# A change to a kernel

A Trainium2 kernel in raw Bass. Each change is traced through the code before it is run; then its result is given, and at the end why.

## The inputs

From the reference program:

~~~python
kernel_name = 'mk_rec_standalone_d1_rec_r8_9e02f9'
_drawn_inputs = setup_inputs
def setup_inputs(seed: int=0):
    np.random.seed(seed)
    _w = jnp.asarray
    def _rec_inputs():
        import jax
        import jax.numpy as jnp
        _rk = jax.random.key(seed)
        r_input_data = jax.random.uniform(jax.random.fold_in(_rk, 1), (512, 12500), jnp.float32, 0.0, 1)
        return r_input_data
    r_input_data = _rec_inputs()
    def _L0_rec_setup():
        import jax, jax.numpy as jnp
        import numpy as np
        B, N_DIMS, EMBED_DIM = (1024, 12500, 16)
        H1, H2 = (128, 64)
        def _xavier(key, shape):
            fan_in, fan_out = (shape[-1], shape[-2] if len(shape) > 1 else shape[-1])
            lim = jnp.sqrt(6.0 / (fan_in + fan_out)).astype(jnp.float32)
            return jax.random.uniform(key, shape, jnp.float32, -lim, lim)
        key = jax.random.key(seed)
        ks = jax.random.split(key, 9)
        input_data = jax.random.uniform(ks[0], (B, N_DIMS), jnp.float32)
        W_lin = _xavier(ks[1], (1, N_DIMS))
        b_lin = jnp.zeros((1,), jnp.float32)
        factors = _xavier(ks[2], (N_DIMS, EMBED_DIM))
        W1 = _xavier(ks[3], (H1, EMBED_DIM))
        b1 = jnp.zeros((H1,), jnp.float32)
        W2 = _xavier(ks[4], (H2, H1))
        b2 = jnp.zeros((H2,), jnp.float32)
        W3 = _xavier(ks[5], (1, H2))
        b3 = jnp.zeros((1,), jnp.float32)
        return {'input_data': input_data, 'W_lin': W_lin, 'b_lin': b_lin, 'factors': factors, 'W1': W1, 'b1': b1, 'W2': W2, 'b2': b2, 'W3': W3, 'b3': b3}
    _L0_rec_all = _L0_rec_setup()
    _L0_rec_in = {k: v for k, v in _L0_rec_all.items() if k in ('W_lin', 'b_lin', 'factors', 'W1', 'b1', 'W2', 'b2', 'W3', 'b3')}
    del _L0_rec_all
    return {'r_input_data': r_input_data, 'L0_rec_W_lin': _L0_rec_in['W_lin'], 'L0_rec_b_lin': _L0_rec_in['b_lin'], 'L0_rec_factors': _L0_rec_in['factors'], 'L0_rec_W1': _L0_rec_in['W1'], 'L0_rec_b1': _L0_rec_in['b1'], 'L0_rec_W2': _L0_rec_in['W2'], 'L0_rec_b2': _L0_rec_in['b2'], 'L0_rec_W3': _L0_rec_in['W3'], 'L0_rec_b3': _L0_rec_in['b3']}
def setup_inputs(seed=0):
    import zlib
    import numpy as np
    out = dict(_drawn_inputs(seed))
    spreads = {'L0_rec_b1': (0.0, 0.8), 'L0_rec_b2': (0.0, 2.0)}
    factors = {'L0_rec_W2': 4.205,
     'r_input_data': 3.761,
     'L0_rec_W_lin': 8.0,
     'L0_rec_factors': 4.932,
     'L0_rec_W1': 7.117}
    for name, (base, spread) in spreads.items():
        noise = np.random.default_rng([zlib.crc32(name.encode()), seed]).standard_normal(out[name].shape)
        drawn = base * np.exp(spread * noise) if base else spread * noise
        out[name] = jnp.asarray(drawn.astype(out[name].dtype))
    for name, factor in factors.items():
        out[name] = (out[name] * factor).astype(out[name].dtype)
    return out
~~~

## The kernel

This version passes the check below.

~~~python
from contextlib import ExitStack
import concourse.bass as bass
from concourse import mybir
F32 = mybir.dt.float32
BF16 = mybir.dt.bfloat16
ALU = mybir.AluOpType
ACT = mybir.ActivationFunctionType
AX_X = mybir.AxisListType.X
P = 128
B = 512
D = 12500
E = 16
H1, H2 = 128, 64
QUAD = 32
TILES = P // QUAD
BLOCK = B // TILES
HALF = B // 2
CHUNKS = -(-D // P)
W = E + 1
ROWS = W + 1
GROUP = TILES
GW = GROUP * W
XW = GROUP * B
ROW = XW + GW
STRIDE = -(-ROW // P) * P
RING = 4
LAPS = 6
GROUPS = LAPS * RING
HEAD = 2
ENDS = 4
assert (GROUPS - 1) * GROUP + HEAD + ENDS == CHUNKS
SHARE = XW * 5 // 8
EARLY = RING - 1
C_W1 = 0
C_W2 = C_W1 + H1
C_W3 = C_W2 + H2
C_B2 = C_W3 + 2
C_SUMS = C_B2 + 1
C_A = C_SUMS + 2
C_B = C_A + 1
C_PAIR = C_B + 1
C_ONE = C_PAIR + TILES
C_ALL = C_ONE + 1
FIRST = HEAD * B + GW + ENDS * W
END_W = (RING - 1) * STRIDE + ROW
SPACE = -(-(END_W + ENDS * W) // P) * P
ONE_LIN, ONE = 30, 31
def build(nc, groups, first, ends, params, out):
    with ExitStack() as ctx:
        def sb(name, shape, dt=F32):
            return ctx.enter_context(nc.sbuf_tensor(name, shape, dt))
        def psum(name, shape):
            return ctx.enter_context(nc.psum_tensor(name, shape, F32))
        def sem(name):
            return ctx.enter_context(nc.semaphore(name))
        fsqe = sb("fsqe", [P, ENDS, E])
        ge = sb("ge", [P, QUAD])
        xw = sb("xw", [P, SPACE])
        xe = sb("xe", [P, ENDS, B])
        sqe = sb("sqe", [P, ENDS, B])
        part = sb("part", [P, 2, B])
        sq = sb("sq", [P, RING, XW])
        fsq = sb("fsq", [P, RING, GROUP * E])
        gz = sb("gz", [P, RING, GROUP * ROWS])
        pick = sb("pick", [1, P], BF16)
        ones = sb("ones", [1, B], BF16)
        zeros = sb("zeros", [QUAD, B], BF16)
        warm = sb("warm", [P, 1])
        par = sb("par", [P, C_ALL])
        emb_sb = sb("emb_sb", [P, B])
        h1_sb = sb("h1_sb", [P, B])
        h2_sb = sb("h2_sb", [P, HALF])
        line = sb("line", [P, BLOCK])
        s2 = sb("s2", [P, BLOCK])
        sig = sb("sig", [P, BLOCK])
        y = sb("y", [P, BLOCK])
        emb = psum("emb", [P, B])
        h2 = psum("h2", [P, B])
        h1 = [psum(f"h1_{q}", [P, B]) for q in range(TILES)]
        sums = psum("sums", [P, B])
        fin = psum("fin", [P, B])
        loaded = [sem(f"loaded{r}") for r in range(RING)]
        par_loaded = sem("par_loaded")
        end_loaded = [sem(f"end_loaded{t}") for t in range(ENDS)]
        pick_cleared = sem("pick_cleared")
        inits_set = sem("inits_set")
        act_squared = sem("act_squared")
        dve_squared = sem("dve_squared")
        embedded = sem("embedded")
        squares_used = sem("squares_used")
        fsq_done = sem("fsq_done")
        g_done = sem("g_done")
        rest_zeroed = sem("rest_zeroed")
        end_fsq = sem("end_fsq")
        end_g = sem("end_g")
        end_squared = sem("end_squared")
        part_done = sem("part_done")
        ends_added = sem("ends_added")
        last_squared = sem("last_squared")
        emb_copied = [sem(f"emb_copied{q}") for q in range(TILES)]
        h1_done = sem("h1_done")
        h1_relu = [sem(f"h1_relu{q}") for q in range(TILES)]
        h2_done = sem("h2_done")
        h2_relu = sem("h2_relu")
        sums_done = sem("sums_done")
        line_done = sem("line_done")
        s2_done = sem("s2_done")
        fin_done = sem("fin_done")
        sig_done = sem("sig_done")
        y_done = sem("y_done")
        stored = sem("stored")
        def slot_row(r, a, b):
            at = (r - 1) % RING * STRIDE
            return xw[:, at + a:at + b]
        def factors(row):
            return row.rearrange("p (c k) -> p c k", k=W)[:, :, 0:E]
        def samples(r, a, b):
            return slot_row(r, a, b)
        end_weights = xw[:, END_W:END_W + ENDS * W]
        def quarter(q):
            return slice(q * BLOCK, (q + 1) * BLOCK)
        def squares_weights(r, c):
            return gz[:, r, c * ROWS:(c + 1) * ROWS]
        h2_bank = (h2, emb)
        def pair(k):
            return slice(k * BLOCK, (k + 1) * BLOCK)
        b2 = par[:, C_B2:C_B2 + 1]
        block = ctx.enter_context(nc.Block())
        @block.sync
        def _(sp):
            sp.dma_start(xw[:, END_W + ENDS * W - FIRST:END_W + ENDS * W], first).then_inc(loaded[0], 16)
            for n in range(1, GROUPS):
                if n >= RING:
                    sp.wait_ge(embedded, n - RING + 1)
                    sp.wait_ge(act_squared, n - RING + 2)
                    sp.wait_ge(dve_squared, n - RING + 2)
                sp.dma_start(slot_row(n % RING, 0, ROW), groups[n - 1, :, 0:ROW]).then_inc(loaded[n % RING], 16)
            for t in range(ENDS):
                sp.dma_start(xe[:, t, :], ends[t]).then_inc(end_loaded[t], 16)
            sp.dma_start(par[:, :], params).then_inc(par_loaded, 16)
            sp.wait_ge(y_done, 1)
            sp.dma_start(out.rearrange("(q b) -> q b", b=BLOCK), y[::QUAD, :]).then_inc(stored, 16)
            sp.wait_ge(stored, 16)
        @block.gpsimd
        def _(pool):
            nc.gpsimd.memset(samples(0, 0, XW - HEAD * B), 0.0).then_inc(rest_zeroed, 1)
            nc.gpsimd.memset(gz[:, EARLY, :], 0.0).then_inc(g_done, 1)
            nc.gpsimd.memset(gz[:, 0:EARLY, :], 0.0).then_inc(squares_used, EARLY)
            nc.gpsimd.memset(sq[:, RING - 1, SHARE:XW], 0.0).then_inc(dve_squared, 1)
        @block.scalar
        def _(act):
            nc.scalar.activation(warm[:, :], nc.const_aps.tensor(0.0, (P, 1), F32), ACT.Sigmoid)
            act.wait_ge(rest_zeroed, 1)
            act.wait_ge(act_squared, 1)
            with act.Fori(0, LAPS) as lap:
                for r in range(RING):
                    act.wait_ge(loaded[r], (lap + 1) * 16)
                    act.wait_ge(squares_used, lap * RING + r + 1)
                    nc.scalar.activation(sq[:, r, 0:SHARE], samples(r, 0, SHARE), ACT.Square).then_inc(act_squared, 1)
            for t in (1, 2):
                act.wait_ge(end_loaded[t], 16)
                nc.scalar.activation(sqe[:, t, :], xe[:, t, :], ACT.Square).then_inc(end_squared, 1)
            act.wait_ge(embedded, GROUPS + 1)
            for q in range(TILES):
                nc.scalar.copy(emb_sb[:, quarter(q)], emb[:, quarter(q)]).then_inc(emb_copied[q], 1)
            for q in (2, 3):
                act.wait_ge(h1_done, q + 1)
                nc.scalar.activation(h1_sb[:, quarter(q)], h1[q][:, 0:BLOCK], ACT.Relu).then_inc(h1_relu[q], 1)
            act.wait_ge(par_loaded, 16)
            for k in (0, 1):
                act.wait_ge(h2_done, 2 * k + 2)
                nc.scalar.activation(h2_sb[:, pair(k)], h2_bank[k][:, 0:BLOCK], ACT.Relu, bias=b2).then_inc(h2_relu, 1)
            act.wait_ge(fin_done, 1)
            nc.scalar.activation(sig[:, :], fin[:, 0:BLOCK], ACT.Sigmoid).then_inc(sig_done, 1)
        @block.vector
        def _(dve):
            def factor_squares(dst, f):
                return nc.vector.scalar_tensor_tensor(out=dst, in0=f, scalar=-0.5, in1=f, op0=ALU.mult, op1=ALU.mult)
            nc.vector.memset(zeros[:, :], 0.0).then_inc(inits_set, 1)
            nc.vector.memset(pick[:, :], 0.0).then_inc(pick_cleared, 1)
            nc.vector.memset(ones[:, :], 1.0).then_inc(inits_set, 1)
            dve.wait_ge(pick_cleared, 1)
            nc.vector.memset(pick[:, ONE_LIN:ONE + 1], 1.0).then_inc(inits_set, 1)
            nc.vector.memset(sq[:, RING - 1, 0:SHARE], 0.0).then_inc(act_squared, 1)
            dve.wait_ge(loaded[0], 16)
            factor_squares(fsqe[:, :, :], factors(end_weights)).then_inc(end_fsq, 1)
            dve.wait_ge(end_fsq, 1)
            nc.vector.tensor_reduce(ge[:, 0:ENDS], fsqe[:, :, :], AX_X, ALU.add).then_inc(end_g, 1)
            dve.wait_ge(rest_zeroed, 1)
            dve.wait_ge(g_done, 1)
            dve.wait_ge(dve_squared, 1)
            with dve.Fori(0, LAPS) as lap:
                for r in range(RING):
                    dve.wait_ge(loaded[r], (lap + 1) * 16)
                    dve.wait_ge(squares_used, lap * RING + r + 1)
                    slot = fsq[:, r, :].rearrange("p (c k) -> p c k", k=E)
                    factor_squares(slot, factors(slot_row(r, XW, ROW))).then_inc(fsq_done, 1)
                    dve.wait_ge(fsq_done, lap * RING + r + 1)
                    sums_at = gz[:, r, :].rearrange("p (c k) -> p c k", k=ROWS)[:, :, W]
                    nc.vector.tensor_reduce(sums_at, slot, AX_X, ALU.add).then_inc(g_done, 1)
                    x = samples(r, SHARE, XW)
                    nc.vector.tensor_tensor(sq[:, r, SHARE:XW], x, x, ALU.mult).then_inc(dve_squared, 1)
            def scaled(out, a, t, b, op):
                return nc.vector.scalar_tensor_tensor(out=out, in0=a, scalar=ge[:, t:t + 1], in1=b, op0=ALU.mult, op1=op)
            dve.wait_ge(end_loaded[0], 16)
            dve.wait_ge(end_g, 1)
            scaled(part[:, 0, :], xe[:, 0, :], 0, xe[:, 0, :], ALU.mult).then_inc(part_done, 1)
            dve.wait_ge(end_squared, 1)
            dve.wait_ge(part_done, 1)
            scaled(part[:, 1, :], sqe[:, 1, :], 1, part[:, 0, :], ALU.add).then_inc(ends_added, 1)
            dve.wait_ge(end_loaded[3], 16)
            scaled(sqe[:, 3, :], xe[:, 3, :], 3, xe[:, 3, :], ALU.mult).then_inc(last_squared, 1)
            for q in (0, 1):
                dve.wait_ge(h1_done, q + 1)
                nc.vector.tensor_scalar(h1_sb[:, quarter(q)], h1[q][:, 0:BLOCK], 0.0, None, ALU.max).then_inc(h1_relu[q], 1)
            dve.wait_ge(par_loaded, 16)
            dve.wait_ge(sums_done, 1)
            nc.vector.tensor_scalar(line[:, :], sums[:, 0:BLOCK], par[:, C_A:C_A + 1], par[:, C_B:C_B + 1],
                                    ALU.mult, ALU.add).then_inc(line_done, 1)
            dve.wait_ge(line_done, 1)
            nc.vector.tensor_tensor(s2[:, :], sums[:, 0:BLOCK], line[:, :], ALU.mult).then_inc(s2_done, 1)
            dve.wait_ge(sig_done, 1)
            nc.vector.tensor_scalar(y[:, :], sig[:, :], 5.0, 0.5, ALU.mult, ALU.add).then_inc(y_done, 1)
        @block.tensor
        def _(pe):
            def add(acc, weights, data):
                return nc.tensor.matmul(acc, weights, data, start=False, stop=True, skip_group_check=True)
            pe.wait_ge(inits_set, 3)
            for acc in (sums, fin):
                nc.tensor.matmul(acc[:, 0:BLOCK], zeros[:, 0:P], zeros[:, 0:BLOCK], start=True, stop=True)
            nc.tensor.matmul(emb[:, :], pick[:, :], ones[:, :], start=True, stop=True)
            def emb_products(r):
                for c in range(GROUP):
                    last = add(emb[QUAD * c:QUAD * c + W, :], slot_row(r, XW + c * W, XW + (c + 1) * W),
                               samples(r, c * B, (c + 1) * B))
                return last
            def square_products(r):
                for c in range(GROUP):
                    last = add(emb[QUAD * c:QUAD * c + ROWS, :], squares_weights(r, c), sq[:, r, c * B:(c + 1) * B])
                return last
            pe.wait_ge(rest_zeroed, 1)
            pe.wait_ge(squares_used, EARLY)
            with pe.Fori(0, LAPS) as lap:
                for r in range(RING):
                    pe.wait_ge(act_squared, lap * RING + r + 1)
                    pe.wait_ge(dve_squared, lap * RING + r + 1)
                    pe.wait_ge(g_done, lap * RING + r + 1)
                    square_products((r - 1) % RING).then_inc(squares_used, 1)
                    pe.wait_ge(loaded[r], (lap + 1) * 16)
                    emb_products(r).then_inc(embedded, 1)
            def by_quarters(acc, width, weights, data):
                for q in range(TILES):
                    last = add(acc[QUAD * q:QUAD * q + width, quarter(q)], weights, data[:, quarter(q)])
                return last
            def end_products(t):
                pe.wait_ge(end_loaded[t], 16)
                return by_quarters(emb, W, end_weights[:, t * W:(t + 1) * W], xe[:, t, :])
            def row_product(acc, weights, data, width=1):
                for q in range(TILES):
                    last = add(acc[QUAD * q:QUAD * q + width, 0:BLOCK], weights(q), data(q))
                return last
            def quarters(t):
                return lambda q: t[:, quarter(q)]
            def dense(acc, first, weights, units, data):
                for u in range(0, units, QUAD):
                    last = nc.tensor.matmul(acc[first + u:first + u + QUAD, 0:BLOCK],
                                            par[:, weights + u:weights + u + QUAD], data, start=True, stop=True)
                return last
            def first_layer(q):
                pe.wait_ge(emb_copied[q], 1)
                dense(h1[q], 0, C_W1, H1, emb_sb[:, quarter(q)]).then_inc(h1_done, 1)
            def second_layer(q):
                pe.wait_ge(h1_relu[q], 1)
                dense(h2_bank[q // 2], q % 2 * H2, C_W2, H2, h1_sb[:, quarter(q)]).then_inc(h2_done, 1)
            end_products(0)
            end_products(1)
            pe.wait_ge(act_squared, GROUPS + 1)
            pe.wait_ge(dve_squared, GROUPS + 1)
            pe.wait_ge(g_done, GROUPS + 1)
            square_products(RING - 1)
            end_products(2)
            end_products(3).then_inc(embedded, 1)
            pe.wait_ge(end_g, 1)
            pe.wait_ge(end_squared, 2)
            row_product(fin, lambda q: ge[:, 2:3], quarters(sqe[:, 2, :]))
            pe.wait_ge(par_loaded, 16)
            pe.wait_ge(ends_added, 1)
            row_product(fin, lambda q: par[:, C_ONE:C_ONE + 1], quarters(part[:, 1, :]))
            for q in range(TILES):
                first_layer(q)
            row_product(sums, lambda q: par[:, C_SUMS:C_SUMS + 2], quarters(emb_sb), 2).then_inc(sums_done, 1)
            for q in range(TILES):
                second_layer(q)
            pe.wait_ge(last_squared, 1)
            row_product(fin, lambda q: par[:, C_ONE:C_ONE + 1], quarters(sqe[:, 3, :]))
            pe.wait_ge(s2_done, 1)
            row_product(fin, lambda q: par[:, C_PAIR + q:C_PAIR + q + 1], lambda q: s2[:, :])
            pe.wait_ge(h2_relu, 2)
            row_product(fin, lambda q: par[:, C_W3 + q % 2:C_W3 + q % 2 + 1],
                        lambda q: h2_sb[:, pair(q // 2)]).then_inc(fin_done, 1)
def kernel(r_input_data, L0_rec_W_lin, L0_rec_b_lin, L0_rec_factors, L0_rec_W1, L0_rec_b1,
           L0_rec_W2, L0_rec_b2, L0_rec_W3, L0_rec_b3):
    import numpy as np
    import concourse.bacc as bacc
    from concourse.bass_utils import run_bass_kernel_spmd
    xt = np.asarray(r_input_data).T
    weights = np.concatenate([np.asarray(L0_rec_factors), np.asarray(L0_rec_W_lin).T], axis=1)
    looped = (GROUPS - 1) * GROUP * P
    full = looped + ENDS * P
    groups = np.zeros((GROUPS - 1, P, STRIDE), np.float32)
    groups[:, :, 0:XW] = xt[:looped].reshape(GROUPS - 1, GROUP, P, B).transpose(0, 2, 1, 3).reshape(GROUPS - 1, P, XW)
    groups[:, :, XW:ROW] = weights[:looped].reshape(GROUPS - 1, GROUP, P, W).transpose(0, 2, 1, 3).reshape(GROUPS - 1, P, GW)
    ends = np.ascontiguousarray(xt[looped:full]).reshape(ENDS, P, B)
    first = np.zeros((P, FIRST), np.float32)
    first[:, FIRST - ENDS * W:FIRST] = weights[looped:full].reshape(ENDS, P, W).transpose(1, 0, 2).reshape(P, ENDS * W)
    params = np.zeros((P, C_ALL), np.float32)
    for q in range(0, P, QUAD):
        params[q:q + E, C_W1:C_W1 + H1] = np.asarray(L0_rec_W1).T
        params[q:q + E, C_SUMS] = 1
        params[q + E:q + ROWS, C_SUMS + 1] = 1
        params[q, C_A] = 0.5
        params[q + 1, C_B] = 1
        params[q:q + 2, C_PAIR + q // QUAD] = 1
    params[ONE, C_W1:C_W1 + H1] = np.asarray(L0_rec_b1)
    params[:, C_W2:C_W2 + H2] = np.asarray(L0_rec_W2).T
    for h in range(2):
        params[h * H2:(h + 1) * H2, C_W3 + h] = np.asarray(L0_rec_W3)[0]
        params[h * H2:(h + 1) * H2, C_B2] = np.asarray(L0_rec_b2)
    params[ONE_LIN, C_SUMS + 1] = np.asarray(L0_rec_b_lin)[0]
    params[ONE, C_SUMS + 1] = np.asarray(L0_rec_b3)[0]
    params[:, C_ONE] = 1
    for c in range(HEAD):
        x, w = xt[full + c * P:full + (c + 1) * P], weights[full + c * P:full + (c + 1) * P]
        at = HEAD * B + (GROUP - HEAD + c) * W
        first[:len(x), c * B:(c + 1) * B] = x
        first[:len(x), at:at + W] = w
    nc = bacc.Bacc("TRN2", target_bir_lowering=False, num_devices=1)
    arrays = {"groups": groups, "first": first, "ends": ends, "params": params}
    args = [nc.dram_tensor(name, a.shape, F32, kind="ExternalInput").ap() for name, a in arrays.items()]
    args.append(nc.dram_tensor("out", (B,), F32, kind="ExternalOutput").ap())
    build(nc, *args)
    return run_bass_kernel_spmd(nc, [arrays], core_ids=[0]).results[0]["out"]
~~~

## The check

Each version is built for the chip and then run in the instruction-level simulator with its race detector on. The run must end, and the outputs must be finite and agree with the reference within bounds. A version can fail by a data race, a semaphore race, a deadlock, NaN or inf, wrong values, a read of memory that it has not written, or a refusal by the build. The simulator fills memory that was never written with NaN and refuses most reads of bytes that still belong to an earlier tile.

## Change 1, to the kernel above

~~~diff
--- before.py
+++ after.py
@@ -22,15 +22,16 @@
 GW = GROUP * W
 XW = GROUP * B
 ROW = XW + GW
-STRIDE = -(-ROW // P) * P
-RING = 4
-LAPS = 6
-GROUPS = LAPS * RING
+PAIR = 2 * ROW
+RING = 3
+LAPS = 4
+PAIRS = LAPS * RING
+GROUPS = 2 * PAIRS
 HEAD = 2
 ENDS = 4
 assert (GROUPS - 1) * GROUP + HEAD + ENDS == CHUNKS
 SHARE = XW * 5 // 8
-EARLY = RING - 1
+EARLY = 1
 C_W1 = 0
 C_W2 = C_W1 + H1
 C_W3 = C_W2 + H2
@@ -41,11 +42,10 @@
 C_PAIR = C_B + 1
 C_ONE = C_PAIR + TILES
 C_ALL = C_ONE + 1
-FIRST = HEAD * B + GW + ENDS * W
-END_W = (RING - 1) * STRIDE + ROW
-SPACE = -(-(END_W + ENDS * W) // P) * P
+FIRST = HEAD * B + GW + ROW + ENDS * W
+END_W = RING * PAIR
 ONE_LIN, ONE = 30, 31
-def build(nc, groups, first, ends, params, out):
+def build(nc, first, pairs, lasts, ends, params, out):
     with ExitStack() as ctx:
         def sb(name, shape, dt=F32):
             return ctx.enter_context(nc.sbuf_tensor(name, shape, dt))
@@ -55,13 +55,13 @@
             return ctx.enter_context(nc.semaphore(name))
         fsqe = sb("fsqe", [P, ENDS, E])
         ge = sb("ge", [P, QUAD])
-        xw = sb("xw", [P, SPACE])
+        xw = sb("xw", [P, END_W + ENDS * W])
         xe = sb("xe", [P, ENDS, B])
         sqe = sb("sqe", [P, ENDS, B])
         part = sb("part", [P, 2, B])
-        sq = sb("sq", [P, RING, XW])
-        fsq = sb("fsq", [P, RING, GROUP * E])
-        gz = sb("gz", [P, RING, GROUP * ROWS])
+        sq = sb("sq", [P, 2, XW])
+        fsq = sb("fsq", [P, 2, GROUP * E])
+        gz = sb("gz", [P, 2, GROUP * ROWS])
         pick = sb("pick", [1, P], BF16)
         ones = sb("ones", [1, B], BF16)
         zeros = sb("zeros", [QUAD, B], BF16)
@@ -80,6 +80,8 @@
         sums = psum("sums", [P, B])
         fin = psum("fin", [P, B])
         loaded = [sem(f"loaded{r}") for r in range(RING)]
+        last_loaded = sem("last_loaded")
+        seconds = sem("seconds")
         par_loaded = sem("par_loaded")
         end_loaded = [sem(f"end_loaded{t}") for t in range(ENDS)]
         pick_cleared = sem("pick_cleared")
@@ -109,32 +111,38 @@
         sig_done = sem("sig_done")
         y_done = sem("y_done")
         stored = sem("stored")
-        def slot_row(r, a, b):
-            at = (r - 1) % RING * STRIDE
+        def pair_row(r, a, b):
+            at = (r - 1) % RING * PAIR
             return xw[:, at + a:at + b]
+        def slot_row(g, a, b):
+            return pair_row(g // 2, g % 2 * ROW + a, g % 2 * ROW + b)
         def factors(row):
             return row.rearrange("p (c k) -> p c k", k=W)[:, :, 0:E]
-        def samples(r, a, b):
-            return slot_row(r, a, b)
         end_weights = xw[:, END_W:END_W + ENDS * W]
         def quarter(q):
             return slice(q * BLOCK, (q + 1) * BLOCK)
         def squares_weights(r, c):
             return gz[:, r, c * ROWS:(c + 1) * ROWS]
         h2_bank = (h2, emb)
-        def pair(k):
+        def couple(k):
             return slice(k * BLOCK, (k + 1) * BLOCK)
         b2 = par[:, C_B2:C_B2 + 1]
         block = ctx.enter_context(nc.Block())
         @block.sync
         def _(sp):
             sp.dma_start(xw[:, END_W + ENDS * W - FIRST:END_W + ENDS * W], first).then_inc(loaded[0], 16)
-            for n in range(1, GROUPS):
+            for n in range(1, PAIRS):
+                r = n % RING
                 if n >= RING:
-                    sp.wait_ge(embedded, n - RING + 1)
-                    sp.wait_ge(act_squared, n - RING + 2)
-                    sp.wait_ge(dve_squared, n - RING + 2)
-                sp.dma_start(slot_row(n % RING, 0, ROW), groups[n - 1, :, 0:ROW]).then_inc(loaded[n % RING], 16)
+                    used = 2 * (n - RING + 1)
+                    sp.wait_ge(embedded, used)
+                    sp.wait_ge(act_squared, used + 1)
+                    sp.wait_ge(dve_squared, used + 1)
+                if n < PAIRS - 1:
+                    sp.dma_start(pair_row(r, 0, PAIR), pairs[n - 1]).then_inc(loaded[r], 16)
+                else:
+                    sp.dma_start(pair_row(r, 0, ROW), lasts[0]).then_inc(loaded[r], 16)
+                    sp.dma_start(pair_row(r, ROW, PAIR), lasts[1]).then_inc(last_loaded, 16)
             for t in range(ENDS):
                 sp.dma_start(xe[:, t, :], ends[t]).then_inc(end_loaded[t], 16)
             sp.dma_start(par[:, :], params).then_inc(par_loaded, 16)
@@ -143,20 +151,28 @@
             sp.wait_ge(stored, 16)
         @block.gpsimd
         def _(pool):
-            nc.gpsimd.memset(samples(0, 0, XW - HEAD * B), 0.0).then_inc(rest_zeroed, 1)
-            nc.gpsimd.memset(gz[:, EARLY, :], 0.0).then_inc(g_done, 1)
-            nc.gpsimd.memset(gz[:, 0:EARLY, :], 0.0).then_inc(squares_used, EARLY)
-            nc.gpsimd.memset(sq[:, RING - 1, SHARE:XW], 0.0).then_inc(dve_squared, 1)
+            nc.gpsimd.memset(slot_row(0, 0, XW - HEAD * B), 0.0).then_inc(rest_zeroed, 1)
+            nc.gpsimd.memset(gz[:, 1, :], 0.0).then_inc(g_done, 1)
+            nc.gpsimd.memset(gz[:, 0, :], 0.0).then_inc(squares_used, EARLY)
+            nc.gpsimd.memset(sq[:, 1, SHARE:XW], 0.0).then_inc(dve_squared, 1)
+            for n in range(PAIRS - 1):
+                pool.wait_ge(loaded[n % RING], (n // RING + 1) * 16)
+                pool.sem_inc(seconds, 1)
+            pool.wait_ge(last_loaded, 16)
+            pool.sem_inc(seconds, 1)
         @block.scalar
         def _(act):
             nc.scalar.activation(warm[:, :], nc.const_aps.tensor(0.0, (P, 1), F32), ACT.Sigmoid)
             act.wait_ge(rest_zeroed, 1)
             act.wait_ge(act_squared, 1)
             with act.Fori(0, LAPS) as lap:
-                for r in range(RING):
-                    act.wait_ge(loaded[r], (lap + 1) * 16)
-                    act.wait_ge(squares_used, lap * RING + r + 1)
-                    nc.scalar.activation(sq[:, r, 0:SHARE], samples(r, 0, SHARE), ACT.Square).then_inc(act_squared, 1)
+                for g in range(2 * RING):
+                    if g % 2 == 0:
+                        act.wait_ge(loaded[g // 2], (lap + 1) * 16)
+                    else:
+                        act.wait_ge(seconds, lap * RING + g // 2 + 1)
+                    act.wait_ge(squares_used, lap * 2 * RING + g + 1)
+                    nc.scalar.activation(sq[:, g % 2, 0:SHARE], slot_row(g, 0, SHARE), ACT.Square).then_inc(act_squared, 1)
             for t in (1, 2):
                 act.wait_ge(end_loaded[t], 16)
                 nc.scalar.activation(sqe[:, t, :], xe[:, t, :], ACT.Square).then_inc(end_squared, 1)
@@ -169,7 +185,7 @@
             act.wait_ge(par_loaded, 16)
             for k in (0, 1):
                 act.wait_ge(h2_done, 2 * k + 2)
-                nc.scalar.activation(h2_sb[:, pair(k)], h2_bank[k][:, 0:BLOCK], ACT.Relu, bias=b2).then_inc(h2_relu, 1)
+                nc.scalar.activation(h2_sb[:, couple(k)], h2_bank[k][:, 0:BLOCK], ACT.Relu, bias=b2).then_inc(h2_relu, 1)
             act.wait_ge(fin_done, 1)
             nc.scalar.activation(sig[:, :], fin[:, 0:BLOCK], ACT.Sigmoid).then_inc(sig_done, 1)
         @block.vector
@@ -181,7 +197,7 @@
             nc.vector.memset(ones[:, :], 1.0).then_inc(inits_set, 1)
             dve.wait_ge(pick_cleared, 1)
             nc.vector.memset(pick[:, ONE_LIN:ONE + 1], 1.0).then_inc(inits_set, 1)
-            nc.vector.memset(sq[:, RING - 1, 0:SHARE], 0.0).then_inc(act_squared, 1)
+            nc.vector.memset(sq[:, 1, 0:SHARE], 0.0).then_inc(act_squared, 1)
             dve.wait_ge(loaded[0], 16)
             factor_squares(fsqe[:, :, :], factors(end_weights)).then_inc(end_fsq, 1)
             dve.wait_ge(end_fsq, 1)
@@ -190,16 +206,19 @@
             dve.wait_ge(g_done, 1)
             dve.wait_ge(dve_squared, 1)
             with dve.Fori(0, LAPS) as lap:
-                for r in range(RING):
-                    dve.wait_ge(loaded[r], (lap + 1) * 16)
-                    dve.wait_ge(squares_used, lap * RING + r + 1)
-                    slot = fsq[:, r, :].rearrange("p (c k) -> p c k", k=E)
-                    factor_squares(slot, factors(slot_row(r, XW, ROW))).then_inc(fsq_done, 1)
-                    dve.wait_ge(fsq_done, lap * RING + r + 1)
-                    sums_at = gz[:, r, :].rearrange("p (c k) -> p c k", k=ROWS)[:, :, W]
+                for g in range(2 * RING):
+                    if g % 2 == 0:
+                        dve.wait_ge(loaded[g // 2], (lap + 1) * 16)
+                    else:
+                        dve.wait_ge(seconds, lap * RING + g // 2 + 1)
+                    dve.wait_ge(squares_used, lap * 2 * RING + g + 1)
+                    slot = fsq[:, g % 2, :].rearrange("p (c k) -> p c k", k=E)
+                    factor_squares(slot, factors(slot_row(g, XW, ROW))).then_inc(fsq_done, 1)
+                    dve.wait_ge(fsq_done, lap * 2 * RING + g + 1)
+                    sums_at = gz[:, g % 2, :].rearrange("p (c k) -> p c k", k=ROWS)[:, :, W]
                     nc.vector.tensor_reduce(sums_at, slot, AX_X, ALU.add).then_inc(g_done, 1)
-                    x = samples(r, SHARE, XW)
-                    nc.vector.tensor_tensor(sq[:, r, SHARE:XW], x, x, ALU.mult).then_inc(dve_squared, 1)
+                    x = slot_row(g, SHARE, XW)
+                    nc.vector.tensor_tensor(sq[:, g % 2, SHARE:XW], x, x, ALU.mult).then_inc(dve_squared, 1)
             def scaled(out, a, t, b, op):
                 return nc.vector.scalar_tensor_tensor(out=out, in0=a, scalar=ge[:, t:t + 1], in1=b, op0=ALU.mult, op1=op)
             dve.wait_ge(end_loaded[0], 16)
@@ -229,25 +248,33 @@
             for acc in (sums, fin):
                 nc.tensor.matmul(acc[:, 0:BLOCK], zeros[:, 0:P], zeros[:, 0:BLOCK], start=True, stop=True)
             nc.tensor.matmul(emb[:, :], pick[:, :], ones[:, :], start=True, stop=True)
-            def emb_products(r):
+            def emb_products(r, g):
+                g += 2 * r
                 for c in range(GROUP):
-                    last = add(emb[QUAD * c:QUAD * c + W, :], slot_row(r, XW + c * W, XW + (c + 1) * W),
-                               samples(r, c * B, (c + 1) * B))
-                return last
-            def square_products(r):
+                    last = add(emb[QUAD * c:QUAD * c + W, :], slot_row(g, XW + c * W, XW + (c + 1) * W),
+                               slot_row(g, c * B, (c + 1) * B))
+                return last
+            def square_products(g):
                 for c in range(GROUP):
-                    last = add(emb[QUAD * c:QUAD * c + ROWS, :], squares_weights(r, c), sq[:, r, c * B:(c + 1) * B])
+                    last = add(emb[QUAD * c:QUAD * c + ROWS, :], squares_weights(g, c), sq[:, g, c * B:(c + 1) * B])
                 return last
             pe.wait_ge(rest_zeroed, 1)
             pe.wait_ge(squares_used, EARLY)
-            with pe.Fori(0, LAPS) as lap:
-                for r in range(RING):
-                    pe.wait_ge(act_squared, lap * RING + r + 1)
-                    pe.wait_ge(dve_squared, lap * RING + r + 1)
-                    pe.wait_ge(g_done, lap * RING + r + 1)
-                    square_products((r - 1) % RING).then_inc(squares_used, 1)
-                    pe.wait_ge(loaded[r], (lap + 1) * 16)
-                    emb_products(r).then_inc(embedded, 1)
+            with pe.Fori(0, LAPS) as lap, pe.Fori(0, RING) as turn:
+                for g in range(2):
+                    pair = lap * RING + turn
+                    pe.wait_ge(act_squared, pair * 2 + g + 1)
+                    pe.wait_ge(dve_squared, pair * 2 + g + 1)
+                    pe.wait_ge(g_done, pair * 2 + g + 1)
+                    square_products(1 - g).then_inc(squares_used, 1)
+                    if g == 1:
+                        pe.wait_ge(seconds, pair + 1)
+                    slot = pe.to_reg(turn)
+                    for r in range(RING):
+                        with pe.If_eq(slot, r):
+                            if g == 0:
+                                pe.wait_ge(loaded[r], (lap + 1) * 16)
+                            emb_products(r, g).then_inc(embedded, 1)
             def by_quarters(acc, width, weights, data):
                 for q in range(TILES):
                     last = add(acc[QUAD * q:QUAD * q + width, quarter(q)], weights, data[:, quarter(q)])
@@ -277,7 +304,7 @@
             pe.wait_ge(act_squared, GROUPS + 1)
             pe.wait_ge(dve_squared, GROUPS + 1)
             pe.wait_ge(g_done, GROUPS + 1)
-            square_products(RING - 1)
+            square_products(1)
             end_products(2)
             end_products(3).then_inc(embedded, 1)
             pe.wait_ge(end_g, 1)
@@ -297,7 +324,7 @@
             row_product(fin, lambda q: par[:, C_PAIR + q:C_PAIR + q + 1], lambda q: s2[:, :])
             pe.wait_ge(h2_relu, 2)
             row_product(fin, lambda q: par[:, C_W3 + q % 2:C_W3 + q % 2 + 1],
-                        lambda q: h2_sb[:, pair(q // 2)]).then_inc(fin_done, 1)
+                        lambda q: h2_sb[:, couple(q // 2)]).then_inc(fin_done, 1)
 def kernel(r_input_data, L0_rec_W_lin, L0_rec_b_lin, L0_rec_factors, L0_rec_W1, L0_rec_b1,
            L0_rec_W2, L0_rec_b2, L0_rec_W3, L0_rec_b3):
     import numpy as np
@@ -307,11 +334,14 @@
     weights = np.concatenate([np.asarray(L0_rec_factors), np.asarray(L0_rec_W_lin).T], axis=1)
     looped = (GROUPS - 1) * GROUP * P
     full = looped + ENDS * P
-    groups = np.zeros((GROUPS - 1, P, STRIDE), np.float32)
+    groups = np.zeros((GROUPS - 1, P, ROW), np.float32)
     groups[:, :, 0:XW] = xt[:looped].reshape(GROUPS - 1, GROUP, P, B).transpose(0, 2, 1, 3).reshape(GROUPS - 1, P, XW)
     groups[:, :, XW:ROW] = weights[:looped].reshape(GROUPS - 1, GROUP, P, W).transpose(0, 2, 1, 3).reshape(GROUPS - 1, P, GW)
+    pairs = groups[1:-2].reshape(PAIRS - 2, 2, P, ROW).transpose(0, 2, 1, 3).reshape(PAIRS - 2, P, PAIR)
+    lasts = groups[-2:]
     ends = np.ascontiguousarray(xt[looped:full]).reshape(ENDS, P, B)
     first = np.zeros((P, FIRST), np.float32)
+    first[:, FIRST - ENDS * W - ROW:FIRST - ENDS * W] = groups[0]
     first[:, FIRST - ENDS * W:FIRST] = weights[looped:full].reshape(ENDS, P, W).transpose(1, 0, 2).reshape(P, ENDS * W)
     params = np.zeros((P, C_ALL), np.float32)
     for q in range(0, P, QUAD):
@@ -335,7 +365,8 @@
         first[:len(x), c * B:(c + 1) * B] = x
         first[:len(x), at:at + W] = w
     nc = bacc.Bacc("TRN2", target_bir_lowering=False, num_devices=1)
-    arrays = {"groups": groups, "first": first, "ends": ends, "params": params}
+    arrays = {"first": first, "pairs": np.ascontiguousarray(pairs), "lasts": np.ascontiguousarray(lasts), "ends": ends,
+              "params": params}
     args = [nc.dram_tensor(name, a.shape, F32, kind="ExternalInput").ap() for name, a in arrays.items()]
     args.append(nc.dram_tensor("out", (B,), F32, kind="ExternalOutput").ap())
     build(nc, *args)
~~~

### Trace

1. Hunks, in order.
   - Constants: `PAIR = 2 * ROW`, `RING = 3`, `LAPS = 4`, `PAIRS`, `GROUPS`, `EARLY = 1`, `FIRST`, `END_W`.
   - `build` takes `first, pairs, lasts, ends, params, out`.
   - `xw` is resized; `sq`, `fsq` and `gz` go from four slots to two. Semaphores `last_loaded` and `seconds` are new.
   - `pair_row` and `slot_row` are rewritten, and the helper `pair` becomes `couple`.
   - SP loads pairs, with the last one in two halves. Pool memsets move and Pool relays loads into `seconds`.
   - ACT and DVE loop over six groups per lap.
   - PE has nested `Fori` loops and `If_eq` branches; the tail uses `square_products(1)`.
   - The host packing of `pairs`, `lasts` and `first` changes.

2. Constants. W=17, ROWS=18, GW=68, XW=2048, ROW=2116, PAIR=4232. PAIRS=12, GROUPS=24. CHUNKS=98, and 23*4+2+4=98, so the assert holds. FIRST=1024+68+2116+68=3276 and END_W=12696. `xw` is 12764 floats, 51,056 bytes per partition, about 15.7 KB more than before, while `sq` gives back 16,384 bytes. Space is no concern.

3. Does the first transfer land where the slots expect it? It fills 9488..12764. `pair_row(0)` starts at (−1)%3=2, so 8464. Group 0 is 8464..10580 and group 1 is 10580..12696. The head samples fill 9488..10512 (group 0 offsets 1024..2048), and weights fill 10512..10580. `groups[0]` fills group 1, then the end weights fill 12696..12764. Pool's `memset(slot_row(0, 0, XW - HEAD * B), 0.0)` covers 8464..9488, disjoint from the DMA. Every byte has one writer, including the zero weights of chunks 0 and 1.

4. Host packing. `groups` has 23 entries. `groups[1:-2]` is 1..20, reshaped to 10 = PAIRS−2 pairs; n=1..10 loads `pairs[n-1]`. n=11 loads `lasts`, which are groups 21 and 22. Stream group G holds `groups[G-1]`, with samples and weights moving together. The transpose to (pair, P, 2, ROW) matches a row of PAIR. The argument order matches the array dictionary. `par` packing is untouched.

5. May SP overwrite a slot too early? n=3 (r=0): `used`=2, waits `embedded` ≥2, `act_squared` ≥3, `dve_squared` ≥3. The squares counters start with one memset each, so 3 means groups 0 and 1 squared. DVE's factor read precedes its `fsq_done` wait and the later square of the same group. The second `emb_products` gives 2, and the Trainium skill's TensorE page says matmuls complete in program order, so earlier reads are finished. n=7: used=10, pair 4 (groups 8, 9) is done. n=11: used=18, pair 8 (groups 16, 17) is done, and both halves of r=2 are free. The end weights lie outside every pair slot. WAR holds.

6. Load counters. `loaded[2]` receives n=2,5,8,11, giving 16,32,48,64; lap 3 waits for 64. Could a later DMA satisfy an earlier wait? n=3 issues only after `embedded` 2, which needs PE past `loaded[0]` ≥16, and ACT and DVE have squared group 1 so they passed it as well. Pool's own wait is new: PE's group 1 needs `seconds` ≥1, which Pool gives after its wait on `loaded[0]`. For n generally, `embedded` 2(n−2) needs `seconds` n−2, so Pool has passed pair n−3. No two transfers overlap on one semaphore.

7. Does `seconds` really mean the second half has landed? Pool waits for n=0..10 on `loaded[n % RING]` at (n//3+1)*16, e.g. n=10 waits `loaded[1]` ≥64, then increments. Those transfers carry both halves. The twelfth increment follows `last_loaded` ≥16. Consumers ask `lap * RING + g // 2 + 1`: group 1 asks 1, group 13 (lap 2, g 1) asks 7, group 23 asks 12. Only Pool increments it, each after the full count of 16. The increment is a sequencer act with no data of Pool's engine to publish, so the skill's warning about increments after an engine instruction does not bite. The memsets signal through their own semaphores.

8. Two squares buffers: is anyone overwriting unread squares? Writing group G waits `squares_used` ≥G+1. The value starts at 1 from Pool, and PE iteration K raises it to K+2 after multiplying squares of group K−1. So G+1 arrives after iteration G−1, which consumed group G−2, the prior user of buffer G%2. G=0 needs 1: buffer 0 was never in use, and the increment covers the `gz[:, 0, :]` memset. G=1 needs 2: iteration 0 has consumed the zeros in buffer 1. G=23 needs 24, iteration 22. Safe for `sq` and `gz`.

9. `fsq` with two slots: factor squares of G overwrite what the reduce of G−2 read. PE iteration G−1 waited `g_done` ≥G, meaning the initial memset plus groups 0..G−2. The order is explicit.

10. PE side. Iteration G waits G+1 on three counters: initial one plus groups 0..G−1. G=0 reads buffer 1: `sq` from the DVE and Pool memsets, `gz` from Pool. G=1 reads buffer 0: the reduce wrote column 17 of each 18, the memset the rest. `1 - g` gives 1 for even groups and 0 for odd. After the loop the waits ask 25 = 1+24, and group 23 sits in buffer 1.

11. Mixed increments. `squares_used`: Pool adds 1, and PE waits for it before adding. `act_squared` and `dve_squared`: ACT and DVE wait for the memset's 1 first; DVE waits for `g_done` ≥1 also. No wait can be met by the wrong engine.

12. Branches. `pair = lap * RING + turn`, so pair*2+g+1 gives 1 at the start, 14 at lap 2, turn 0, g 1, and 24 at the end. `slot = pe.to_reg(turn)` is recomputed within each turn, so it is not stale. Exactly one r of 0..2 matches, so `embedded` rises once per group. `emb_products(r, g)` makes g+2r in its own scope; `slot_row` yields pair r. For g==0 the branch waits `loaded[r]`; for g==1 `seconds` was waited beforehand. Total `embedded` is 24+1=25, as ACT expects.

13. Is there a cycle? ACT's group G needs PE iteration G−1, which needs ACT's group G−2 and the load of G−1. SP's pair n needs only groups through 2(n−2)−1. Pool needs loads alone. Every dependency points backwards, so it drains. Operands remain fp32 SBUF inputs at multiples of 4 bytes, and PSUM outputs and flags are unchanged. No old call to `pair(...)` remains.

14. Forecast: a pass. The riskiest new access is an odd group's read of the second half through Pool's relay; `pool.wait_ge(loaded[n % RING], (n // RING + 1) * 16)` before `sem_inc`, with `last_loaded` for the final half, closes it. The remaining doubt is the builder's handling of the nested loops, `to_reg` and `If_eq`, where no printed line shows a fault.

Verdict before the run: it passes the check (chance of passing: 88 in 100).

### Result

The version passed the check.

## Why change 1 passed

A near version failed with a data race:

~~~text
RaceCondition: Single-core race (core 0)
WRITE(sq) without proper synchronization with prior op READ(sq) which is PE instruction #4, but this WRITE is only synchronized with PE instructions through #0.
Prior Instruction I-340 :  PE Matmult wait:S[g_done]>=R[PE_tmp_335] out=[dt.float32@emb_set:[[512, 18], [1, 512]]] in=[dt.float32@sq_set+2048:[[4096, 128], [1, 512]], dt.float32@gz_set+72:[[144, 128], [1, 18]]] start_tensor_calc=False stop_tensor_calc=True tile_size=(128, 32) tile_position=(0, 0) 
[cut]
~~~

From that version to this one:

~~~diff
--- before.py
+++ after.py
@@ -172,5 +172,5 @@
                     else:
                         act.wait_ge(seconds, lap * RING + g // 2 + 1)
-                    act.wait_ge(squares_used, lap * 2 * RING + g)
+                    act.wait_ge(squares_used, lap * 2 * RING + g + 1)
                     nc.scalar.activation(sq[:, g % 2, 0:SHARE], slot_row(g, 0, SHARE), ACT.Square).then_inc(act_squared, 1)
             for t in (1, 2):
@@ -212,5 +212,5 @@
                     else:
                         dve.wait_ge(seconds, lap * RING + g // 2 + 1)
-                    dve.wait_ge(squares_used, lap * 2 * RING + g)
+                    dve.wait_ge(squares_used, lap * 2 * RING + g + 1)
                     slot = fsq[:, g % 2, :].rearrange("p (c k) -> p c k", k=E)
                     factor_squares(slot, factors(slot_row(g, XW, ROW))).then_inc(fsq_done, 1)
~~~

The change cuts `sq`, `gz` and `fsq` from four slots to two, so each squares write reuses the buffer of two groups before. The place most easily broken is the producers' wait on `squares_used`. Pool's memset gives it 1 (`EARLY`), and PE iteration K raises it to K+2 once `square_products(1 - g)` has read the squares of group K−1. Group G overwrites those of G−2, which iteration G−1 reads, so the wait must ask G+1. `act.wait_ge(squares_used, lap * 2 * RING + g + 1)` and its DVE twin ask exactly that.

The near version asked only G, one PE iteration less. Its message reports a WRITE of `sq` against a PE read at `sq_set+2048`, the second buffer, with `gz_set+72`: 72 = 4*18, also slot 1. The read is PE instruction #4, while the write is synchronised only through #0. Likely the write is group 1's square, which with a wait for 1 needs only Pool's increment while iteration 0 still multiplies the zeros in buffer 1; the message does not name the writer. The rule comes from the code's counts and the message: a write into a reused buffer that another engine reads must be ordered after its last reader, here by the wait for that reader's increment.

On a chip. No chip run of this version is shown, and a pass in the simulator leaves that open.

The trace in hindsight. The forecast was right. Step 8 decided it: "G+1 arrives after iteration G−1, which consumed group G−2", recounted for groups 1 and 23, and the near version's race is the case it tests. Step 9 covers `fsq` through `g_done`, and it holds.

Step 2 is right that "`xw` is 12764 floats, 51,056 bytes per partition, about 15.7 KB more than before". The old `END_W` was 3*2176+2116 = 8644, and `SPACE` was 8712 rounded up to 8832 floats, 35,328 bytes; the growth is 15,728 bytes. 

The pass settles, for the build and simulator, step 14's doubt on nested loops, `to_reg` and `If_eq`.

To carry over. When a change reduces the slots of a buffer shared between engines, recount each producer's wait against the iteration that last reads the slot, including the initial increment and the first reuse of a zeroed slot.
